# Cross-attention stage: reordered value projections at the start, and a rewritten last trip and drain after the context loop

A Trainium2 kernel in Tile, reviewed for correctness before it was run.

## The reference

~~~python
import numpy as np
import jax
import jax.numpy as jnp
def _softmax(x, axis=-1):
    return jax.nn.softmax(x, axis=axis)
def _gelu(x):
    return jax.nn.gelu(x, approximate=True)
def _silu(x):
    return jax.nn.silu(x)
def _sigmoid(x):
    return jax.nn.sigmoid(x)
def _layernorm(x, axis=-1, eps=1e-05):
    m = jnp.mean(x, axis=axis, keepdims=True)
    v = jnp.var(x, axis=axis, keepdims=True)
    return (x - m) / jnp.sqrt(v + eps)
def _scatter_add(tgt, idx, src, axis=0):
    return tgt.at[idx].add(src)
def _segment_sum(src, seg, n):
    return jax.ops.segment_sum(src, seg, n)
kernel_name = 'mk_perceiver_d1_seqx_r2_40a6de'
def setup_inputs(seed: int=0):
    np.random.seed(seed)
    _w = jnp.asarray
    def _rec_inputs():
        import jax
        import jax.numpy as jnp
        _rk = jax.random.key(seed)
        x = -0.0002928 + 1 * jax.random.normal(jax.random.fold_in(_rk, 1), (4, 128, 512), jnp.float32)
        _lenS = 128 - jax.random.randint(jax.random.fold_in(_rk, 7), (4,), 0, max(1, 128 // 4) + 1, jnp.int32)
        _lenS2 = 2048 - jax.random.randint(jax.random.fold_in(_rk, 8), (4,), 0, max(1, 2048 // 4) + 1, jnp.int32)
        _ctx_1024P = jax.random.normal(jax.random.fold_in(_rk, 11), (4, 16, 512), jnp.float32)
        _ctx_1024c = jax.random.dirichlet(jax.random.fold_in(_rk, 511), 0.3 * jnp.ones((16,), jnp.float32), (4, 2048))
        _ctx_1024t = jnp.einsum('bsk,bkd->bsd', _ctx_1024c, _ctx_1024P)
        _ctx_1024t = _ctx_1024t * jax.lax.rsqrt(jnp.mean(jnp.square(_ctx_1024t)) + 1e-12) * 0.953939
        ctx_1024 = -1.39393e-06 + 0.999914 * (_ctx_1024t + 0.3 * jax.random.normal(jax.random.fold_in(_rk, 611), (4, 2048, 512), jnp.float32))
        return (x, ctx_1024)
    x, ctx_1024 = _rec_inputs()
    def _L0_xattn_setup():
        import jax, jax.numpy as jnp
        import numpy as np
        B, S, D, H = (2, 1024, 512, 16)
        DK = D // H
        key = jax.random.key(seed)
        ks = jax.random.split(key, 11)
        s = 1.0 / np.sqrt(D)
        w = lambda k: jax.random.normal(k, (D, D), jnp.float32) * s
        b = lambda k: jax.random.normal(k, (D,), jnp.float32) * s
        return {'query': jax.random.normal(ks[0], (B, S, D), jnp.float32), 'key': jax.random.normal(ks[1], (B, S, D), jnp.float32), 'value': jax.random.normal(ks[2], (B, S, D), jnp.float32), 'Wq': w(ks[3]), 'bq': b(ks[4]), 'Wk': w(ks[5]), 'bk': b(ks[6]), 'Wv': w(ks[7]), 'bv': b(ks[8]), 'Wo': w(ks[9]), 'bo': b(ks[10])}
    _L0_xattn_all = _L0_xattn_setup()
    _L0_xattn_in = {k: v for k, v in _L0_xattn_all.items() if k in ('Wq', 'bq', 'Wk', 'bk', 'Wv', 'bv', 'Wo', 'bo')}
    del _L0_xattn_all
    def _L0_attn_setup():
        import jax, jax.numpy as jnp
        import numpy as np
        N_HEADS = 16
        MAX_DIST = 64
        key = jax.random.key(seed)
        ks = jax.random.split(key, 7)
        B, S, D = (16, 256, 512)
        hd = D // N_HEADS
        num_rel = 2 * MAX_DIST + 1
        s = 0.02
        return {'x': jax.random.normal(ks[0], (B, S, D), dtype=jnp.float32), 'Wq': jax.random.normal(ks[1], (D, D), dtype=jnp.float32) * s, 'Wk': jax.random.normal(ks[2], (D, D), dtype=jnp.float32) * s, 'Wv': jax.random.normal(ks[3], (D, D), dtype=jnp.float32) * s, 'Eq': jax.random.normal(ks[4], (num_rel, hd), dtype=jnp.float32) * s, 'Ek': jax.random.normal(ks[5], (num_rel, hd), dtype=jnp.float32) * s, 'Ev': jax.random.normal(ks[6], (num_rel, hd), dtype=jnp.float32) * s}
    _L0_attn_all = _L0_attn_setup()
    _L0_attn_in = {k: v for k, v in _L0_attn_all.items() if k in ('Wq', 'Wk', 'Wv', 'Eq', 'Ek', 'Ev')}
    del _L0_attn_all
    def _L0_ffn_setup():
        import jax, jax.numpy as jnp
        import numpy as np
        import math
        DIM = 512
        NUM_HEADS = 16
        SHARED_HEADS = 1
        ROUTED_HEADS = 3
        HEAD_DIM = DIM // NUM_HEADS
        B, N = (2, 1024)
        key = jax.random.key(seed)
        ks = jax.random.split(key, 16)
        s = 1.0 / math.sqrt(DIM)
        inp = {'x': jax.random.normal(ks[0], (B, N, DIM), dtype=jnp.float32), 'Wq': jax.random.uniform(ks[1], (DIM, DIM), minval=-s, maxval=s), 'bq': jax.random.uniform(ks[2], (DIM,), minval=-s, maxval=s), 'Wk': jax.random.uniform(ks[3], (DIM, DIM), minval=-s, maxval=s), 'bk': jax.random.uniform(ks[4], (DIM,), minval=-s, maxval=s), 'Wv': jax.random.uniform(ks[5], (DIM, DIM), minval=-s, maxval=s), 'bv': jax.random.uniform(ks[6], (DIM,), minval=-s, maxval=s), 'Wp': jax.random.uniform(ks[7], (DIM, DIM), minval=-s, maxval=s), 'bp': jax.random.uniform(ks[8], (DIM,), minval=-s, maxval=s), 'Wr': jax.random.uniform(ks[9], (NUM_HEADS - SHARED_HEADS, DIM), minval=-s, maxval=s), 'br': jax.random.uniform(ks[10], (NUM_HEADS - SHARED_HEADS,), minval=-s, maxval=s), 'Ws': jax.random.uniform(ks[11], (2, DIM), minval=-s, maxval=s), 'bs': jax.random.uniform(ks[12], (2,), minval=-s, maxval=s), 'temperature': jnp.full((NUM_HEADS, 1, 1), float(np.log(np.expm1(1.0 / 0.24))), dtype=jnp.float32), 'query_embedding': 0.02 * jax.random.normal(ks[13], (NUM_HEADS, 1, HEAD_DIM), dtype=jnp.float32)}
        return inp
    _L0_ffn_all = _L0_ffn_setup()
    _L0_ffn_in = {k: v for k, v in _L0_ffn_all.items() if k in ('Wq', 'bq', 'Wk', 'bk', 'Wv', 'bv', 'Wp', 'bp', 'Wr', 'br', 'Ws', 'bs', 'temperature', 'query_embedding')}
    del _L0_ffn_all
    return {'x': x, 'ctx_1024': ctx_1024, 'L0_xattn_Wq': _L0_xattn_in['Wq'], 'L0_xattn_bq': _L0_xattn_in['bq'], 'L0_xattn_Wk': _L0_xattn_in['Wk'], 'L0_xattn_bk': _L0_xattn_in['bk'], 'L0_xattn_Wv': _L0_xattn_in['Wv'], 'L0_xattn_bv': _L0_xattn_in['bv'], 'L0_xattn_Wo': _L0_xattn_in['Wo'], 'L0_xattn_bo': _L0_xattn_in['bo'], 'L0_attn_Wq': _L0_attn_in['Wq'], 'L0_attn_Wk': _L0_attn_in['Wk'], 'L0_attn_Wv': _L0_attn_in['Wv'], 'L0_attn_Eq': _L0_attn_in['Eq'], 'L0_attn_Ek': _L0_attn_in['Ek'], 'L0_attn_Ev': _L0_attn_in['Ev'], 'L0_ffn_Wq': _L0_ffn_in['Wq'], 'L0_ffn_bq': _L0_ffn_in['bq'], 'L0_ffn_Wk': _L0_ffn_in['Wk'], 'L0_ffn_bk': _L0_ffn_in['bk'], 'L0_ffn_Wv': _L0_ffn_in['Wv'], 'L0_ffn_bv': _L0_ffn_in['bv'], 'L0_ffn_Wp': _L0_ffn_in['Wp'], 'L0_ffn_bp': _L0_ffn_in['bp'], 'L0_ffn_Wr': _L0_ffn_in['Wr'], 'L0_ffn_br': _L0_ffn_in['br'], 'L0_ffn_Ws': _L0_ffn_in['Ws'], 'L0_ffn_bs': _L0_ffn_in['bs'], 'L0_ffn_temperature': _L0_ffn_in['temperature'], 'L0_ffn_query_embedding': _L0_ffn_in['query_embedding']}
def reference(x, ctx_1024, L0_xattn_Wq, L0_xattn_bq, L0_xattn_Wk, L0_xattn_bk, L0_xattn_Wv, L0_xattn_bv, L0_xattn_Wo, L0_xattn_bo, L0_attn_Wq, L0_attn_Wk, L0_attn_Wv, L0_attn_Eq, L0_attn_Ek, L0_attn_Ev, L0_ffn_Wq, L0_ffn_bq, L0_ffn_Wk, L0_ffn_bk, L0_ffn_Wv, L0_ffn_bv, L0_ffn_Wp, L0_ffn_bp, L0_ffn_Wr, L0_ffn_br, L0_ffn_Ws, L0_ffn_bs, L0_ffn_temperature, L0_ffn_query_embedding):
    import jax
    import jax.numpy as jnp
    def _L0_xattn_ref(query, key, value, Wq, bq, Wk, bk, Wv, bv, Wo, bo):
        import jax, jax.numpy as jnp
        import numpy as np
        B, S, D, H = (2, 1024, 512, 16)
        DK = D // H
        Bq, Sq, _ = query.shape
        Sk = key.shape[1]
        q = (query @ Wq + bq).reshape(Bq, Sq, H, DK)
        k = (key @ Wk + bk).reshape(Bq, Sk, H, DK)
        v = (value @ Wv + bv).reshape(Bq, Sk, H, DK)
        scores = jnp.einsum('bqhd,bkhd->hbqk', q, k) / np.sqrt(DK)
        attn = jax.nn.softmax(scores.reshape(H * Bq, Sq, Sk), axis=0).reshape(H, Bq, Sq, Sk)
        out = jnp.einsum('hbqk,bkhd->bqhd', attn, v).reshape(Bq, Sq, H * DK)
        return out @ Wo + bo
    def _L0_attn_ref(x, Wq, Wk, Wv, Eq, Ek, Ev):
        import jax, jax.numpy as jnp
        import numpy as np
        N_HEADS = 16
        MAX_DIST = 64
        B, S, D = x.shape
        H = N_HEADS
        hd = D // H
        r = jnp.arange(S)
        rel = jnp.clip(r[:, None] - r[None, :], -MAX_DIST, MAX_DIST) + MAX_DIST
        def proj(W):
            return jnp.einsum('bsd,de->bse', x, W).reshape(B, S, H, hd).transpose(0, 2, 1, 3)
        q, k, v = (proj(Wq), proj(Wk), proj(Wv))
        a_q = Eq[rel]
        a_k = Ek[rel]
        a_v = Ev[rel]
        content = jnp.einsum('bhld,bhmd->bhlm', q, k)
        rel_k = jnp.einsum('bhld,lmd->bhlm', q, a_k)
        rel_q = jnp.einsum('bhmd,lmd->bhlm', k, a_q)
        pos_pos = jnp.einsum('lmd,lmd->lm', a_q, a_k)
        scale = 1.0 / hd ** 0.5
        logits = (content + rel_k + rel_q + pos_pos) * scale
        attn = jax.nn.softmax(logits, axis=-1)
        out = jnp.einsum('bhlm,bhmd->bhld', attn, v) + jnp.einsum('bhlm,lmd->bhld', attn, a_v)
        return out.transpose(0, 2, 1, 3).reshape(B, S, D)
    def _L0_ffn_ref(x, Wq, bq, Wk, bk, Wv, bv, Wp, bp, Wr, br, Ws, bs, temperature, query_embedding):
        import jax, jax.numpy as jnp
        import numpy as np
        import math
        DIM = 512
        NUM_HEADS = 16
        SHARED_HEADS = 1
        ROUTED_HEADS = 3
        HEAD_DIM = DIM // NUM_HEADS
        B, N = (2, 1024)
        Bsz, Nn, C = x.shape
        H, hd = (NUM_HEADS, HEAD_DIM)
        def heads(W, b):
            y = x @ W.T + b
            return y.reshape(Bsz, Nn, H, hd).transpose(0, 2, 1, 3)
        q = heads(Wq, bq)
        k = heads(Wk, bk)
        v = heads(Wv, bv)
        q_norm = q / jnp.linalg.norm(q, axis=-1, keepdims=True)
        q_scaled = (q_norm + query_embedding[None]) * jax.nn.softplus(temperature)[None]
        attn = jnp.einsum('bhqd,bhkd->bhqk', q_scaled, k) / math.sqrt(hd)
        attn = jax.nn.softmax(attn, axis=-1)
        h = jnp.einsum('bhqk,bhkd->bhqd', attn, v)
        h = h.transpose(0, 2, 1, 3).reshape(Bsz, Nn, C)
        gates = jax.nn.softmax(h @ Wr.T + br, axis=-1)
        _, idx = jax.lax.top_k(gates, ROUTED_HEADS)
        mask = jax.nn.one_hot(idx, H - SHARED_HEADS, dtype=gates.dtype).sum(axis=-2)
        routed_gates = gates * mask * ROUTED_HEADS
        sw = jax.nn.softmax(h @ Ws.T + bs, axis=-1)
        shared_gates = sw * SHARED_HEADS
        weight_0 = sw * 2.0
        shared_gates = weight_0[..., 0:1] * shared_gates
        routed_gates = weight_0[..., 1:2] * routed_gates
        masked_gates = jnp.concatenate([shared_gates, routed_gates], axis=-1)
        out = h * masked_gates.sum(axis=-1, keepdims=True)
        return out @ Wp.T + bp
    x = x + _L0_xattn_ref(_layernorm(x, axis=-1), ctx_1024, ctx_1024, L0_xattn_Wq, L0_xattn_bq, L0_xattn_Wk, L0_xattn_bk, L0_xattn_Wv, L0_xattn_bv, L0_xattn_Wo, L0_xattn_bo)
    x = x + _L0_attn_ref(_layernorm(x, axis=-1), L0_attn_Wq, L0_attn_Wk, L0_attn_Wv, L0_attn_Eq, L0_attn_Ek, L0_attn_Ev)
    x = x + _L0_ffn_ref(_layernorm(x, axis=-1), L0_ffn_Wq, L0_ffn_bq, L0_ffn_Wk, L0_ffn_bk, L0_ffn_Wv, L0_ffn_bv, L0_ffn_Wp, L0_ffn_bp, L0_ffn_Wr, L0_ffn_br, L0_ffn_Ws, L0_ffn_bs, L0_ffn_temperature, L0_ffn_query_embedding)
    return x
_drawn_inputs = setup_inputs
def setup_inputs(seed=0):
    import zlib
    import numpy as np
    out = dict(_drawn_inputs(seed))
    spreads = {'L0_ffn_temperature': (4.151041507720947, 0.6)}
    factors = {'L0_xattn_bo': 24.718,
     'L0_attn_Wq': 8.0,
     'L0_attn_Wk': 8.0,
     'L0_attn_Wv': 2.979,
     'L0_attn_Eq': 64.0,
     'L0_attn_Ek': 64.0,
     'L0_attn_Ev': 64.0,
     'L0_ffn_Wq': 138.682,
     'L0_ffn_bq': 200.0,
     'L0_ffn_Wk': 26.143,
     'L0_ffn_bk': 200.0,
     'L0_ffn_bv': 28.361,
     'L0_ffn_bp': 45.671,
     'L0_ffn_Wr': 200.0,
     'L0_ffn_br': 200.0,
     'L0_ffn_Ws': 8.0,
     'L0_ffn_bs': 200.0,
     'L0_ffn_query_embedding': 89.801}
    for name, (base, spread) in spreads.items():
        noise = np.random.default_rng([zlib.crc32(name.encode()), seed]).standard_normal(out[name].shape)
        drawn = base * np.exp(spread * noise) if base else spread * noise
        out[name] = jnp.asarray(drawn.astype(out[name].dtype))
    for name, factor in factors.items():
        out[name] = (out[name] * factor).astype(out[name].dtype)
    return out
~~~

## The kernel before

This version passed the check below.

Parts that the change does not touch are left out, as marked.

~~~python
import math
from contextlib import ExitStack
import concourse.bass as bass
import concourse.tile as tile
from concourse import mybir
from concourse.masks import make_identity
from concourse._compat import with_exitstack
F32 = mybir.dt.float32
AF = mybir.ActivationFunctionType
ALU = mybir.AluOpType
AX = mybir.AxisListType
@with_exitstack
def perceiver_layer(ctx: ExitStack, tc: tile.TileContext, a: dict, out: bass.AP):
    nc = tc.nc
    P = 128
    B, T, D = a["x"].shape
    H = 16
    HD = D // H
    C = D // P
    NH = P // HD
    NK = a["ctxT"].shape[0]
    NF = H * B
    SCALE = 1.0 / math.sqrt(HD)
    PSUM = bass.MemoryType.PSUM
    const = ctx.enter_context(tc.tile_pool(name="const", bufs=1))
    wpool = ctx.enter_context(tc.tile_pool(name="w", bufs=3))
    xpool = ctx.enter_context(tc.tile_pool(name="x", bufs=1))
    tpool = ctx.enter_context(tc.tile_pool(name="xT", bufs=1))
    tmp = ctx.enter_context(tc.tile_pool(name="tmp", bufs=4))
    small = ctx.enter_context(tc.tile_pool(name="small", bufs=2))
    dram = ctx.enter_context(tc.tile_pool(name="dram", bufs=1, space=bass.MemoryType.DRAM))
    def load_w(name, eng):
        w = wpool.tile([P, C, D], F32, tag="w", name=f"w_{name}")
        eng.dma_start(out=w, in_=a[name].rearrange("(c p) o -> p c o", p=P))
        return w
    def load_const(name, shape, src, pool=const):
        t = pool.tile(shape, F32, tag=name, name=name)
        nc.gpsimd.dma_start(out=t, in_=src)
        return t
    def load_row(name, n, pool=const):
        return load_const(f"row_{name}", [P, n], a[name].partition_broadcast(P), pool)
    s1 = ctx.enter_context(ExitStack())
    ctp = s1.enter_context(tc.tile_pool(name="s1_ct", bufs=3))
    cts = {}
    def load_ctx(n):
        cts[n] = ctp.tile([P, C, B * T], F32, tag="ct", name=f"ct{n}")
        return cts[n]
    wk = wpool.tile([P, C, D], F32, tag="w", name="w_xattn_Wk")
    load_ctx(0)
    for k in range(C):
        nc.sync.dma_start(out=cts[0][:, k, :], in_=a["ctxT"][0, :, k, :])
        nc.scalar.dma_start(out=wk[:, k, :], in_=a["xattn_Wk"][k * P : (k + 1) * P, :])
    bk = load_const("bk", [P, C], a["xattn_bk"])
    bq = load_const("bq", [P, C], a["xattn_bq"])
    x1 = xpool.tile([P, B, D], F32, tag="x", name="x1")
    for b in range(B):
        nc.sync.dma_start(out=x1[:, b, :], in_=a["x"][b])
    wv = load_w("xattn_Wv", nc.scalar)
    wq = load_w("xattn_Wq", nc.sync)
    bv_row = load_row("xattn_bv", D)
    nc.sync.dma_start(out=load_ctx(1), in_=a["ctxT"][1])
    ident = const.tile([P, P], F32, tag="ident", name="ident")
    make_identity(nc, ident)
    eps = const.tile([P, 1], F32, tag="eps", name="eps")
    nc.gpsimd.memset(eps, 1e-5)
    temp = load_row("ffn_temperature", H)
    sp = const.tile([P, H], F32, tag="sp", name="sp")
    def softplus():
        spa = small.tile([P, H], F32, tag="spa", name="spa")
# ... lines 70 to 78 left out
    NJ = T // NG4
    pos = const.tile([P, T], F32, tag="pos", name="pos")
    pos_dram = dram.tile([1, 2 * T], F32, tag="pos_dram", name="pos_dram")
    def position_table(rel, bank, tabk0, tabq):
        ones = rel.tile([HD, 1], F32, tag="ones", name="ones")
        nc.gpsimd.memset(ones, 1.0)
        flip = rel.tile([P, T], F32, tag="flip", name="flip")
# ... lines 86 to 97 left out
        yield
        ps = bank("pps")
        nc.tensor.matmul(ps[0:1, 0 : 2 * T], lhsT=ones, rhs=tabk0, start=True, stop=True)
        prow = rel.tile([1, 2 * T], F32, tag="prow", name="prow")
        nc.scalar.copy(prow, ps[0:1, 0 : 2 * T])
        nc.sync.dma_start(out=pos_dram, in_=prow)
        posr = rel.tile([P, T], F32, tag="posr", name="posr")
        nc.sync.dma_start(out=posr, in_=bass.AP(pos_dram.tensor, pos_dram.offset, [[1, P], [1, T]]))
        yield
        ps = bank("pflip")[:, 0:T]
        nc.tensor.matmul(ps, lhsT=posr, rhs=flip, start=True, stop=True)
        nc.scalar.copy(pos, ps)
        yield
    def layernorm_T(src, pool, n, before=None):
        st = small.tile([P, B, 6], F32, tag="st", name=f"st{n}")
        mv = small.tile([P, B, 2], F32, tag="mv", name=f"mv{n}")
        rstd = small.tile([P, B], F32, tag="rstd", name=f"rstd{n}")
        nmr = small.tile([P, B], F32, tag="nmr", name=f"nmr{n}")
        xT = tpool.tile([P, C, B * T], F32, tag="xT", name=f"xT{n}")
        xn = {}
        def statistics(b):
            nc.vector.bn_stats(st[:, b, :], src[b])
            nc.vector.bn_aggr(mv[:, b, :], st[:, b, :])
        def root(bs):
            nc.scalar.activation(rstd[:, bs], mv[:, bs, 1], AF.Sqrt, bias=eps)
        def normalised(b):
            xn[b] = tmp.tile([P, D], F32, tag="xn", name=f"xn{n}_{b}")
            nc.vector.tensor_scalar(xn[b], src[b], mv[:, b, 0:1], rstd[:, b : b + 1], ALU.subtract, ALU.mult)
        def normalised_act(b):
            xn[b] = tmp.tile([P, D], F32, tag="xn", name=f"xn{n}_{b}")
            nc.scalar.activation(xn[b], src[b], AF.Identity, bias=nmr[:, b : b + 1], scale=rstd[:, b : b + 1])
        def turned(b, eng=nc.scalar.copy):
            transpose_to(xT[:, :, b * T : (b + 1) * T], xn[b], pool, f"xT{n}_{b}", eng)
        if before:
            for b in range(B):
                statistics(b)
            root(slice(0, B))
            nc.vector.reciprocal(rstd, rstd)
            for b in range(B):
                normalised(b)
            before()
            for b in range(B):
                turned(b)
        else:
            first, second = slice(0, 2), slice(2, 4)
            statistics(0)
            statistics(1)
            root(first)
            statistics(2)
            nc.vector.reciprocal(rstd[:, first], rstd[:, first])
            nc.vector.scalar_tensor_tensor(
                nmr[:, first], in0=mv[:, first, 0], scalar=-1.0, in1=rstd[:, first], op0=ALU.mult, op1=ALU.mult
            )
# ... lines 151 to 161 left out
            for b in range(B):
                nc.scalar.copy(x1[:, b, :], src[b])
        return xT
    def transpose_to(dst, src, pool, n, eng=nc.scalar.copy):
        ps = pool.tile([P, C * P], F32, tag="ps", name=f"ps_{n}")
        for c in range(C):
            nc.tensor.transpose(ps[:, c * P : (c + 1) * P], src[:, c * P : (c + 1) * P], ident)
        eng(dst, ps.rearrange("p (c t) -> p c t", c=C))
    def project_T(ps, w, src, c):
        for k in range(C):
            nc.tensor.matmul(
                ps, lhsT=w[:, k, c * P : (c + 1) * P], rhs=src[:, k, :], start=(k == 0), stop=(k == C - 1)
            )
    def project(ps, w, src, b):
        for k in range(C):
            nc.tensor.matmul(
                ps, lhsT=src[:, k, b * T : (b + 1) * T], rhs=w[:, k, :], start=(k == 0), stop=(k == C - 1)
            )
    with s1:
        big = s1.enter_context(tc.tile_pool(name="s1", bufs=1))
        ktp = s1.enter_context(tc.tile_pool(name="s1_kt", bufs=4))
        vp = s1.enter_context(tc.tile_pool(name="s1_v", bufs=9))
        sc = s1.enter_context(tc.tile_pool(name="s1_sc", bufs=10))
        red = s1.enter_context(tc.tile_pool(name="s1_red", bufs=1))
        ps_g = s1.enter_context(tc.tile_pool(name="s1_ps", bufs=2, space=PSUM))
        ps_s = s1.enter_context(tc.tile_pool(name="s1_ps_s", bufs=2, space=PSUM))
        ps_o = s1.enter_context(tc.tile_pool(name="s1_ps_o", bufs=1, space=PSUM))
        ps_m = s1.enter_context(tc.tile_pool(name="s1_ps_m", bufs=1, space=PSUM))
        s1.enter_context(tc.manual_schedule())
        def bank(n):
            return ps_g.tile([P, 512], F32, tag="ps", name=f"ps_{n}")
        def banks(n):
            ts = [ps_s.tile([P, 2, 512], F32, tag="pss", name=f"ps4_{n}_{k}") for k in range(2)]
            return [t[:, k, :] for t in ts for k in range(2)], [t.rearrange("p i f -> p (i f)") for t in ts]
        HALF = NH * B * T // 2
        stat = ps_m.tile([P, 4, T], F32, tag="stat", name="stat")
        kT, v, sg, pss, mxs, sms, zs = {}, {}, {}, {}, {}, {}, {}
        def keys(n, c):
            ps = bank(f"k{n}_{c}")
            project_T(ps, wk, cts[n], c)
            keys_out(n, c, ps)
        def keys_out(n, c, ps):
            kT[n, c] = ktp.tile([P, B * T], F32, tag="kT", name=f"kT{n}_{c}")
            nc.scalar.activation(kT[n, c], ps, AF.Identity, bias=bk[:, c : c + 1])
        def values(n, b):
            v[n, b] = vp.tile([P, D], F32, tag="v", name=f"v{n}_{b}")
            ps = bank(f"v{n}_{b}")
            project(ps, wv, cts[n], b)
            nc.scalar.copy(v[n, b], ps)
            nc.gpsimd.tensor_tensor(v[n, b], v[n, b], bv_row, ALU.add)
        def scores(n, c):
            ps, pss[n, c] = banks(f"s{n}_{c}")
            for b in range(B):
                cols = slice(b * T, (b + 1) * T)
                for i in range(NH):
                    rows = slice(i * HD, (i + 1) * HD)
                    nc.tensor.matmul(
                        ps[i][:, cols], lhsT=kT[n, c][rows, cols], rhs=qT[rows, c, cols], start=True, stop=True
                    )
            sg[n, c] = sc.tile([P, NH * B * T], F32, tag="sg", name=f"sg{n}_{c}")
            if n < 2:
                for k in (1, 0):
                    scores_out(n, c, k)
                    largest_of(n, c, 1 - k)
            else:
                for k in (1, 0):
                    scores_out(n, c, k)
        def scores_out(n, c, k):
            nc.scalar.copy(sg[n, c][:, k * HALF : (k + 1) * HALF], pss[n, c][k])
        def largest_of(n, c, k):
            if c == 0 and k == 0:
                mxs[n] = red.tile([P, HALF], F32, tag="mx", name=f"mx{n}")
                nc.vector.tensor_tensor(mxs[n], sg[n, c][:, HALF:], pss[n, c][0], ALU.max)
            elif c:
                nc.vector.tensor_tensor(mxs[n], mxs[n], pss[n, c][k], ALU.max)
        def largest(n, c):
            if n >= 2:
                largest_of(n, c, 0)
                largest_of(n, c, 1)
        def fold_tail(eng, t, out, op):
            w = HALF // 2
            while w > T:
                eng.tensor_tensor(t[:, 0:w], t[:, 0:w], t[:, w : 2 * w], op)
                w //= 2
            eng.tensor_tensor(out, t[:, 0:w], t[:, w : 2 * w], op)
        def largest_tail(n):
# ... lines 248 to 250 left out
        def over(n, c, row, op):
            g = sg[n, c].rearrange("p (f q) -> p f q", q=T)
            nc.vector.tensor_tensor(g, g, stat[:, row, :].unsqueeze(1).to_broadcast([P, NH * B, T]), op)
        def shifted(n, c):
            over(n, c, n % 2, ALU.subtract)
        def scaled(n, c):
            over(n, c, 2 + n % 2, ALU.mult)
        def exponentials_of(n, c):
            nc.scalar.activation(sg[n, c], sg[n, c], AF.Exp, scale=SCALE)
        def fold(eng, t, g, first):
            if first:
                eng.tensor_tensor(t, g[:, 0:HALF], g[:, HALF:], ALU.add)
            else:
                eng.tensor_tensor(t, t, g[:, 0:HALF], ALU.add)
                eng.tensor_tensor(t, t, g[:, HALF:], ALU.add)
        def total(n, c):
            if c == 0:
                sms[n] = red.tile([P, HALF], F32, tag="sm", name=f"sm{n}")
            fold(nc.gpsimd, sms[n], sg[n, c], c == 0)
        def half_total(n, c):
            nc.gpsimd.tensor_tensor(sms[n], sms[n], sg[n, c][:, 0:HALF], ALU.add)
        def total_tail(eng, n):
            zs[n] = small.tile([P, T], F32, tag="z", name=f"z{n}")
            fold_tail(eng, sms[n], zs[n], ALU.add)
        def inverse(n):
            nc.vector.reciprocal(stat[:, 2 + n % 2, :], zs[n])
        pso = {}
        def attend(n, c, ps=None, onto=False):
            if ps is None:
                ps = ps_o.tile([P, B * T], F32, tag="pso", name=f"pso{n}_{c}")
            pso[n, c] = ps
            for b in range(B):
                for i in range(NH):
                    h = c * NH + i
                    f = i * B + b
                    nc.tensor.matmul(
                        ps[i * HD : (i + 1) * HD, b * T : (b + 1) * T],
                        lhsT=v[n, b][:, h * HD : (h + 1) * HD],
                        rhs=sg[n, c][:, f * T : (f + 1) * T],
                        start=(b == 0 and not onto),
                        stop=True,
                        skip_group_check=True,
                    )
        def accumulate(n, c):
            if n == 0:
                nc.vector.tensor_copy(acc[:, c, :], pso[n, c])
            else:
                nc.vector.tensor_tensor(acc[:, c, :], pso[n, c], acc[:, c, :], ALU.add)
        warm = const.tile([P, P], F32, tag="warm", name="warm")
        nc.vector.memset(warm, 0.0)
        ps = ps_o.tile([P, B * T], F32, tag="pso", name="warm_ps")[:, 0:P]
# ... lines 302 to 304 left out
        nc.scalar.activation(small.tile([P, 1], F32, tag="rt", name="rt0"), eps, AF.Sqrt)
        ps, _ = banks("k0")
        for k in range(C):
            for c in range(C):
                nc.tensor.matmul(
                    ps[c],
                    lhsT=wk[:, k, c * P : (c + 1) * P],
                    rhs=cts[0][:, k, :],
                    start=(k == 0),
                    stop=(k == C - 1),
                )
        for c in range(C):
            keys_out(0, c, ps[c])
        xT = layernorm_T([x1[:, b, :] for b in range(B)], ps_g, 0, before=lambda: values(0, 0))
        bo_row = load_row("xattn_bo", D)
        tabk0 = load_const("tabk0", [HD, 2 * T], a["tabk0"])
        tabq = load_const("tabq", [P, 2 * T], a["tabq"])
        tabk = load_const("tabk", [P, 2 * T], a["tabk"])
        fbk = load_const("fbk", [P, C], a["ffn_bk"])
        qT = big.tile([P, C, B * T], F32, tag="qT", name="qT")
        for c in range(C):
            ps = bank(f"q{c}")
            project_T(ps, wq, xT, c)
            nc.scalar.activation(qT[:, c, :], ps, AF.Identity, bias=bq[:, c : c + 1])
        nc.scalar.activation(small.tile([P, 1], F32, tag="rt", name="rt1"), eps, AF.Exp)
        position = position_table(big, bank, tabk0, tabq)
        next(position)
        wo = load_w("xattn_Wo", nc.scalar)
        acc = tpool.tile([P, C, B * T], F32, tag="xT", name="acc")
        done = None
        for n in range(NK):
            if 0 < n < NK - 1:
                nc.sync.dma_start(out=load_ctx(n + 1), in_=a["ctxT"][n + 1])
            for c in range(C):
                ahead = (n, c + 1) if c + 1 < C else (n + 1, 0)
                if ahead[0] == NK:
                    values(NK - 1, 0)
                elif ahead[0]:
                    keys(*ahead)
                if n:
                    if c == 0:
                        largest_tail(n - 1)
                    shifted(n - 1, c)
                    if n > 1:
                        exponentials_of(n - 1, c)
                        total(n - 1, c)
                if n > 1:
                    values(n - 1, c)
                elif n == 0 and c + 1 < C:
                    values(0, c + 1)
                if done:
                    attend(*done)
                scores(n, c)
                if n == 0 and c == 0:
                    next(position)
                if n == 0 and c == C - 2:
                    for b in range(B):
                        nc.gpsimd.tensor_tensor(x1[:, b, :], x1[:, b, :], bo_row, ALU.add)
                if n == 1:
                    exponentials_of(0, c)
                    total(0, c)
                    if c == 0:
                        next(position)
                if n and c == C - 1:
                    total_tail(nc.gpsimd, n - 1)
                if n >= 2:
                    if c == 0:
                        inverse(n - 2)
                    scaled(n - 2, c)
                    if done:
                        accumulate(*done)
                    done = n - 2, c
                largest(n, c)
        m, n = NK - 2, NK - 1
        attend(*done)
        largest_tail(n)
        values(n, 1)
        shifted(n, 0)
        exponentials_of(n, 0)
        total(n, 0)
        accumulate(*done)
        values(n, 2)
        shifted(n, 1)
        exponentials_of(n, 1)
        total(n, 1)
        shifted(n, 2)
        exponentials_of(n, 2)
        values(n, 3)
        half_total(n, 2)
        shifted(n, 3)
        exponentials_of(n, 3)
        inverse(m)
        scaled(m, 0)
        scaled(m, 1)
        out_ps, _ = banks("out")
        for b in range(B):
            nc.tensor.matmul(out_ps[b], lhsT=ident, rhs=x1[:, b, :], start=True, stop=False)
        ps_sum = bank("sum")
        def sum_up(t, start, stop):
            parts = t.shape[1] // (B * T)
            for k in range(parts):
                nc.tensor.matmul(
                    ps_sum,
                    lhsT=ident,
                    rhs=t[:, k * B * T : (k + 1) * B * T],
                    start=(start and k == 0),
                    stop=(stop and k == parts - 1),
                )
        sum_up(sg[n, 2][:, HALF:], True, False)
        sum_up(sg[n, 3], False, False)
        sum_up(sms[n], False, True)
        attend(m, 0)
        attend(m, 1, bank("m1"))
        scaled(m, 2)
        zs[n] = small.tile([P, T], F32, tag="z", name=f"z{n}")
        nc.vector.tensor_reduce(zs[n], ps_sum.rearrange("p (b q) -> p q b", b=B), axis=AX.X, op=ALU.add)
        inverse(n)
        attend(m, 2, bank("m2"))
        def project_out(k, bs=range(B)):
            for b in bs:
                nc.tensor.matmul(
                    out_ps[b],
                    lhsT=acc[:, k, b * T : (b + 1) * T],
                    rhs=wo[:, k, :],
                    start=False,
                    stop=(k == C - 1),
                )
        scaled(n, 0)
        attend(n, 0, pso[m, 0], True)
        accumulate(n, 0)
        scaled(n, 1)
        project_out(0, range(B - 1))
        attend(n, 1, pso[m, 1], True)
        project_out(0, range(B - 1, B))
        accumulate(n, 1)
        scaled(n, 2)
        project_out(1, range(B - 1))
        attend(n, 2, pso[m, 2], True)
        scaled(m, 3)
        project_out(1, range(B - 1, B))
        accumulate(n, 2)
        scaled(n, 3)
        project_out(2, range(B - 1))
        attend(m, 3)
        attend(n, 3, pso[m, 3], True)
        project_out(2, range(B - 1, B))
        accumulate(n, 3)
        nc.scalar.activation(small.tile([P, 1], F32, tag="rt", name="rt"), eps, AF.Sqrt)
        project_out(3)
        xT = layernorm_T(out_ps, ps_g, 1)
    awq = load_w("attn_Wq", nc.sync)
    awk = load_w("attn_Wk", nc.sync)
    awv = load_w("attn_Wv", nc.sync)
    with ExitStack() as s2:
        big = s2.enter_context(tc.tile_pool(name="s2", bufs=1))
        one = s2.enter_context(tc.tile_pool(name="s2_one", bufs=1))
        s2.enter_context(tc.manual_schedule())
        s2_loop = s2.enter_context(ExitStack())
        ps1 = s2.enter_context(tc.tile_pool(name="s2_ps", bufs=3, space=PSUM))
        psz = s2.enter_context(tc.tile_pool(name="s2_psz", bufs=1, space=PSUM))
        ps4 = s2_loop.enter_context(tc.tile_pool(name="s2_ps4", bufs=2, space=PSUM))
        def bank(n):
            return ps1.tile([P, 512], F32, tag="ps", name=f"s2_{n}")
        def bank_z(n):
            return psz.tile([P, 512], F32, tag="psz", name=f"s2_{n}")
        def banks(n):
            ts = [ps4.tile([P, 2, 512], F32, tag="ps4", name=f"s2_{n}_{k}") for k in range(2)]
            return [t[:, k, :] for t in ts for k in range(2)], ts
        qT = one.tile([P, C, B * T], F32, tag="qT", name="qT2")
        kT = one.tile([P, C, B * T], F32, tag="kT", name="kT2")
        z = big.tile([P, 2, NJ, NF], F32, tag="z", name="z")
        def spread(src, n):
            for g in range(NG4):
                for i in range(NH):
                    from_ = src[i * HD : (i + 1) * HD].rearrange("p c (b g j) -> p g j c b", b=B, g=NG4)
                    to = z[g * HD : (g + 1) * HD, n].rearrange("p j (c i b) -> p i j c b", i=NH, b=B)
                    (nc.scalar.copy if (g * NH + i) % 5 in (1, 3) else nc.vector.tensor_copy)(to[:, i], from_[:, g])
        rk = big.tile([P, NF, T], F32, tag="rk", name="rk")
        lg = big.tile([P, NF, T], F32, tag="lg", name="lg")
# ... lines 484 to 496 left out
        def positions(g, n):
            return slice(g * NJ + n * J8, g * NJ + (n + 1) * J8)
        def relative_k(n):
            ps, _ = banks(f"rk{n}")
# ... lines 501 to 503 left out
        def relative_q(n):
            ps = [bank(f"lg{n}_{g}") for g in range(3)] + [bank_z(f"lg{n}_3")]
            by_position(tabq, 1, n * J8, ps)
            for g in range(NG4):
# ... lines 508 to 514 left out
        v = one.tile([P, B, D], F32, tag="v", name="v2")
        def values(b):
            ps = bank(f"v{b}")
            project(ps, awv, xT, b)
            nc.scalar.copy(v[:, b, :], ps)
        ps, _ = banks("q")
        for c in range(C):
            project_T(ps[c - 2], awq, xT, c)
            (nc.scalar.mul if c % 2 else nc.vector.tensor_scalar_mul)(qT[:, c, :], ps[c - 2], SCALE)
        spread(qT, 0)
        for c in range(C):
            ps = bank(f"k{c}") if c < 3 else bank_z("k3")
            project_T(ps, awk, xT, c)
            (nc.scalar.copy if c % 2 else nc.vector.tensor_copy)(kT[:, c, :], ps)
        spread(kT, 1)
        values(0)
        values(1)
        relative_k(0)
        relative_q(0)
        values(2)
        relative_k(1)
        relative_q(1)
        values(3)
        relative_k(2)
        relative_q(2)
        relative_k(3)
        relative_q(3)
        ev_win = big.tile([P, T, HD], F32, tag="z", name="ev_win")
# ... lines 543 to 546 left out
        eT = big.tile([P, NF, T], F32, tag="eT", name="eT2")
        nm = one.tile([P, NF], F32, tag="nm", name="nm2")
        rs = one.tile([P, NF], F32, tag="rs", name="rs2")
        def logits(c):
            ps, _ = banks(f"l{c}")
            for i in range(NH):
                for b in range(B):
                    nc.tensor.matmul(
# ... lines 555 to 558 left out
                        start=(b == 0),
                        stop=False,
                        skip_group_check=True,
                    )
            for b in range(B):
                cols = slice(b * T, (b + 1) * T)
                for i in range(NH):
                    rows = slice(i * HD, (i + 1) * HD)
                    nc.tensor.matmul(
                        ps[i][:, cols],
                        lhsT=qT[rows, c, cols],
                        rhs=kT[rows, c, cols],
                        start=False,
                        stop=True,
                        skip_group_check=True,
                    )
            return ps
        def of_head(c, i):
            return slice((c * NH + i) * B, (c * NH + i + 1) * B)
        def join(c, ps):
            for i in range(NH):
# ... lines 580 to 583 left out
        def largest(c, i):
            fs = of_head(c, i)
            nc.vector.tensor_reduce(nm[:, fs], lg[:, fs, :], axis=AX.X, op=ALU.max, negate=True)
        def exponentials_of(c, i):
            fs = of_head(c, i)
            for f in range(fs.start, fs.stop):
# ... lines 590 to 598 left out
        def transposed(c, i):
            ps = bank(f"t{c}_{i}")
            fs = of_head(c, i)
            for b in range(B):
                nc.tensor.transpose(ps[:, b * T : (b + 1) * T], lg[:, fs.start + b, :], ident)
            (nc.scalar.copy if i >= 2 else nc.vector.tensor_copy)(
                eT[:, fs, :], ps.rearrange("p (b l) -> p b l", b=B)
            )
        oT = one.tile([P, C, B, T], F32, tag="qT", name="oT2")
        def attend(c, eng):
            ps = bank_z(f"o{c}") if c % 2 else bank(f"o{c}")
            for b in range(B):
                nc.tensor.matmul(
                    ps[:, b * T : (b + 1) * T],
                    lhsT=x1[:, b, c * P : (c + 1) * P],
                    rhs=ident,
                    is_transpose=True,
                    start=(b == 0),
                    stop=False,
                    skip_group_check=True,
                )
            for b in range(B):
                for i in range(NH):
                    h = c * NH + i
                    nc.tensor.matmul(
                        ps[i * HD : (i + 1) * HD, b * T : (b + 1) * T],
                        lhsT=v[:, b, h * HD : (h + 1) * HD],
                        rhs=eT[:, h * B + b, :],
                        start=False,
                        stop=True,
                        skip_group_check=True,
# ... lines 630 to 635 left out
        for c in range(C):
            if c + 1 < C:
                ps = logits(c + 1)
            for i in range(NH):
                exponentials_of(c, i)
            if c + 1 < C:
                join(c + 1, ps)
# ... lines 643 to 649 left out
        psq = s2.enter_context(tc.tile_pool(name="s2_psq", bufs=4, space=PSUM))
        def bank_q(n):
            return psq.tile([P, 512], F32, tag="psq", name=f"s2_{n}")
        nc.scalar.activation(small.tile([P, 1], F32, tag="rt", name="rt2"), eps, AF.Sqrt)
        attend(0, nc.vector.tensor_copy)
        attend(1, nc.vector.tensor_copy)
        for i in range(NH):
            transposed(C - 1, i)
            if i == 1:
                attend(2, nc.vector.tensor_copy)
        oev = one.tile([P, C * B, NG4, J8], F32, tag="kT", name="oev")
        by_8 = oT.rearrange("p c b (g n j) -> p (c b) g n j", g=NG4, j=J8)
        for n in range(NJ // J8):
# ... lines 663 to 674 left out
            if n == 0:
                attend(C - 1, nc.vector.tensor_copy)
            for g in range(NG4):
                from_ = ps[g * HD : (g + 1) * HD].rearrange("p j (c i b) -> p i c b j", i=NH, b=B)
                for i in range(NH):
                    rows = slice(i * HD, (i + 1) * HD)
                    if n % 2:
                        to = oT[rows, :, :, g * NJ + n * J8 : g * NJ + (n + 1) * J8]
                        nc.vector.tensor_tensor(to, from_[:, i], to, ALU.add)
                    else:
                        nc.scalar.copy(
                            oev[rows].rearrange("p (c b) g j -> p c b g j", b=B)[:, :, :, g, :], from_[:, i]
# ... lines 687 to 690 left out
        for b in range(B):
            for c in range(C):
                nc.tensor.transpose(out_ps[b][:, c * P : (c + 1) * P], oT[:, c, b, :], ident)
        xT = layernorm_T(out_ps, ps1, 2)
    fwq = load_w("ffn_WqT", nc.sync)
    fwk = load_w("ffn_WkT", nc.sync)
    fwv = load_w("ffn_WvT", nc.sync)
    fwp = load_w("ffn_WpT", nc.sync)
    with ExitStack() as s3:
        one = s3.enter_context(tc.tile_pool(name="s3_one", bufs=1))
        psl = s3.enter_context(tc.tile_pool(name="s3_psl", bufs=4, space=PSUM))
        psg = s3.enter_context(tc.tile_pool(name="s3_ps", bufs=4, space=PSUM))
        s3.enter_context(tc.manual_schedule())
        def bank(n):
            return psg.tile([P, 512], F32, tag="ps", name=f"s3_{n}")
        def bank_l(n):
            return psl.tile([P, 512], F32, tag="psl", name=f"s3_{n}")
# ... lines 708 to 712 left out
        wrs = one.tile([P, C, HD], F32, tag="wrs", name="wrs")
        nc.gpsimd.memset(wrs, 0.0)
        nc.gpsimd.dma_start(out=wrs[:, :, 0 : H + 1], in_=a["ffn_Wrs"])
        def by_head(t):
            return t.rearrange("p (h d) -> p h d", d=HD)
        def over_d(t):
            return t.unsqueeze(2).to_broadcast([P, H, HD])
        nc.gpsimd.tensor_tensor(by_head(qe_row), by_head(qe_row), over_d(sp), ALU.mult)
        q = one.tile([P, B, D], F32, tag="q", name="q3")
        ss = one.tile([P, B, H], F32, tag="ss", name="ss3")
        def queries(b):
            ps = bank_l(f"q{b}")
            project(ps, fwq, xT, b)
            nc.vector.tensor_tensor(q[:, b, :], ps, fbq_row, ALU.add)
            sq = tmp.tile([P, D], F32, tag="xn", name=f"sq{b}")
            nc.scalar.activation(sq, q[:, b, :], AF.Square)
            return sq
        def lengths(b, sq):
            nc.vector.tensor_reduce(ss[:, b, :], by_head(sq), axis=AX.X, op=ALU.add)
# ... lines 732 to 738 left out
        qT = one.tile([P, C, B * T], F32, tag="qT", name="qT3")
        kT = one.tile([P, C, B * T], F32, tag="kT", name="kT3")
        v = one.tile([P, B, D], F32, tag="v", name="v3")
        def keys(c):
            ps = bank(f"k{c}")
            project_T(ps, fwk, xT, c)
            nc.vector.tensor_scalar(kT[:, c, :], ps, fbk[:, c : c + 1], None, ALU.add)
        def values(b):
            ps = bank(f"v{b}")
            project(ps, fwv, xT, b)
            nc.vector.tensor_tensor(v[:, b, :], ps, fbv_row, ALU.add)
        def queries_turned(c):
            ps = bank(f"qT{c}")
            for b in range(B):
                nc.tensor.transpose(ps[:, b * T : (b + 1) * T], q[:, b, c * P : (c + 1) * P], ident)
            nc.scalar.copy(qT[:, c, :], ps)
        e = one.tile([P, NF, T], F32, tag="e", name="e3")
        eT = one.tile([P, NF, T], F32, tag="eT", name="eT3")
        nm = one.tile([P, NF], F32, tag="nm", name="nm3")
        rs = one.tile([P, NF], F32, tag="rs", name="rs3")
        pss = {}
        def of_head(c, i):
            return slice((c * NH + i) * B, (c * NH + i + 1) * B)
        def logits(c):
            pss[c] = [bank_l(f"l{c}_{i}") for i in range(NH)]
            for b in range(B):
                cols = slice(b * T, (b + 1) * T)
                for i in range(NH):
# ... lines 767 to 769 left out
                    )
        def exponentials_of(c):
            for i in range(NH):
                fs = of_head(c, i)
# ... lines 774 to 790 left out
        def turned(c, i, ps):
            fs = of_head(c, i)
            for b in range(B):
                nc.tensor.transpose(ps[:, b * T : (b + 1) * T], e[:, fs.start + b, :], ident)
            (nc.vector.tensor_copy if i < 2 else nc.scalar.copy)(eT[:, fs, :], ps.rearrange("p (b l) -> p b l", b=B))
        oT = one.tile([P, C, B * T], F32, tag="oT", name="oT3")
        def attend(c, eng):
            ps = bank(f"o{c}")
            for b in range(B):
                for i in range(NH):
# ... lines 801 to 815 left out
        nc.scalar.activation(small.tile([P, 1], F32, tag="rt", name="rt3"), eps, AF.Exp)
# ... lines 817 to 820 left out
        logits(0)
        exponentials_of(0)
        keys(2)
        softmax(0, 0)
        values(0)
        for i in range(1, NH):
            softmax(0, i)
        for c in range(1, C):
            logits(c)
            exponentials_of(c)
            if c == 1:
                keys(3)
            softmax(c, 0)
            values(c)
            for i in range(NH):
                turned(c - 1, i, bank(f"t{c - 1}_{i}"))
                if 0 < i:
                    softmax(c, i)
        for b in range(B):
            nc.gpsimd.tensor_tensor(x1[:, b, :], x1[:, b, :], fbp_row, ALU.add)
        NG = H - 1
        gps = psl.tile([P, T], F32, tag="psl", name="s3_gT")
        def gates(k):
            for b in range(B):
# ... lines 845 to 851 left out
                )
        attend(0, nc.vector.tensor_copy)
        attend(1, nc.vector.tensor_copy)
        attend(2, nc.vector.tensor_copy)
        for i in range(NH):
            turned(C - 1, i, bank(f"t{C - 1}_{i}"))
        for k in range(C - 1):
            gates(k)
        attend(C - 1, nc.scalar.copy)
        def project_out(ps, b, ks):
            for k in ks:
# ... lines 863 to 868 left out
        gT = one.tile([P, T], F32, tag="gT", name="gT")
# ... lines 870 to 873 left out
        TOP = H + 1
        g = one.tile([P, B, TOP + 8], F32, tag="g", name="g")
# ... lines 876 to 883 left out
        m = one.tile([P, 2, B], F32, tag="gm", name="gm")
        z = one.tile([P, 2, B], F32, tag="gz", name="gz")
# ... lines 886 to 896 left out
        gate = one.tile([P, B], F32, tag="gate", name="gate")
        both = one.tile([P, B], F32, tag="both", name="both")
# ... lines 899 to 912 left out
        for b in range(B):
# ... lines 914 to 916 left out
            y = tmp.tile([P, D], F32, tag="xn", name=f"y{b}")
# ... lines 918 to 921 left out
def kernel(**inputs):
# ... lines 923 to 926 left out
    P = 128
# ... lines 928 to 941 left out
    T = i["x"].shape[1]
# ... lines 943 to 961 left out
    for n, v in sent.items():
        arrays[f"in_{n}"] = v = np.ascontiguousarray(v)
        args[n] = nc.dram_tensor(f"in_{n}", v.shape, mybir.dt.from_np(v.dtype), kind="ExternalInput").ap()
    out = nc.dram_tensor("out_0", i["x"].shape, F32, kind="ExternalOutput").ap()
# ... lines 966 to 970 left out
~~~

## The change

The change tries to shorten the two ends of the pipelined cross-attention loop. At the start, the first value projection goes into the otherwise idle `pso` bank and is evacuated after the layer-norm transposes. The second projection follows it, and the last position-table step moves from trip (1, 0) to trip (0, 2). At the end, the last trip skips its scaling and accumulation, so the final chunk's subtract and exponential passes start at once. The leftover chunk's scale, attend and accumulate are then woven into the tail, and more of the last softmax sum moves to TensorE.

~~~diff
--- before.py
+++ after.py
@@ -107,9 +107,9 @@
         ps = bank("pflip")[:, 0:T]
         nc.tensor.matmul(ps, lhsT=posr, rhs=flip, start=True, stop=True)
         nc.scalar.copy(pos, ps)
         yield
-    def layernorm_T(src, pool, n, before=None):
+    def layernorm_T(src, pool, n, before=None, after=None):
         st = small.tile([P, B, 6], F32, tag="st", name=f"st{n}")
         mv = small.tile([P, B, 2], F32, tag="mv", name=f"mv{n}")
         rstd = small.tile([P, B], F32, tag="rstd", name=f"rstd{n}")
         nmr = small.tile([P, B], F32, tag="nmr", name=f"nmr{n}")
@@ -137,8 +137,9 @@
                 normalised(b)
             before()
             for b in range(B):
                 turned(b)
+            after()
         else:
             first, second = slice(0, 2), slice(2, 4)
             statistics(0)
             statistics(1)
@@ -202,12 +203,15 @@
             keys_out(n, c, ps)
         def keys_out(n, c, ps):
             kT[n, c] = ktp.tile([P, B * T], F32, tag="kT", name=f"kT{n}_{c}")
             nc.scalar.activation(kT[n, c], ps, AF.Identity, bias=bk[:, c : c + 1])
-        def values(n, b):
+        def values(n, b, ps=None):
+            values_out(n, b, values_into(n, b, bank(f"v{n}_{b}") if ps is None else ps))
+        def values_into(n, b, ps):
+            project(ps, wv, cts[n], b)
+            return ps
+        def values_out(n, b, ps):
             v[n, b] = vp.tile([P, D], F32, tag="v", name=f"v{n}_{b}")
-            ps = bank(f"v{n}_{b}")
-            project(ps, wv, cts[n], b)
             nc.scalar.copy(v[n, b], ps)
             nc.gpsimd.tensor_tensor(v[n, b], v[n, b], bv_row, ALU.add)
         def scores(n, c):
             ps, pss[n, c] = banks(f"s{n}_{c}")
@@ -218,9 +222,9 @@
                     nc.tensor.matmul(
                         ps[i][:, cols], lhsT=kT[n, c][rows, cols], rhs=qT[rows, c, cols], start=True, stop=True
                     )
             sg[n, c] = sc.tile([P, NH * B * T], F32, tag="sg", name=f"sg{n}_{c}")
-            if n < 2:
+            if n < 2 or (n, c) == (NK - 1, C - 1):
                 for k in (1, 0):
                     scores_out(n, c, k)
                     largest_of(n, c, 1 - k)
             else:
@@ -234,9 +238,9 @@
                 nc.vector.tensor_tensor(mxs[n], sg[n, c][:, HALF:], pss[n, c][0], ALU.max)
             elif c:
                 nc.vector.tensor_tensor(mxs[n], mxs[n], pss[n, c][k], ALU.max)
         def largest(n, c):
-            if n >= 2:
+            if n >= 2 and (n, c) != (NK - 1, C - 1):
                 largest_of(n, c, 0)
                 largest_of(n, c, 1)
         def fold_tail(eng, t, out, op):
             w = HALF // 2
@@ -314,9 +318,16 @@
                     stop=(k == C - 1),
                 )
         for c in range(C):
             keys_out(0, c, ps[c])
-        xT = layernorm_T([x1[:, b, :] for b in range(B)], ps_g, 0, before=lambda: values(0, 0))
+        ps = ps_o.tile([P, B * T], F32, tag="pso", name="ps_v0_0")
+        xT = layernorm_T(
+            [x1[:, b, :] for b in range(B)],
+            ps_g,
+            0,
+            before=lambda: values_into(0, 0, ps),
+            after=lambda: (values_out(0, 0, ps), values(0, 1)),
+        )
         bo_row = load_row("xattn_bo", D)
         tabk0 = load_const("tabk0", [HD, 2 * T], a["tabk0"])
         tabq = load_const("tabq", [P, 2 * T], a["tabq"])
         tabk = load_const("tabk", [P, 2 * T], a["tabk"])
@@ -349,54 +360,47 @@
                         exponentials_of(n - 1, c)
                         total(n - 1, c)
                 if n > 1:
                     values(n - 1, c)
-                elif n == 0 and c + 1 < C:
-                    values(0, c + 1)
+                elif n == 0 and c + 2 < C:
+                    values(0, c + 2)
                 if done:
                     attend(*done)
                 scores(n, c)
                 if n == 0 and c == 0:
                     next(position)
                 if n == 0 and c == C - 2:
+                    next(position)
                     for b in range(B):
                         nc.gpsimd.tensor_tensor(x1[:, b, :], x1[:, b, :], bo_row, ALU.add)
                 if n == 1:
                     exponentials_of(0, c)
                     total(0, c)
-                    if c == 0:
-                        next(position)
                 if n and c == C - 1:
                     total_tail(nc.gpsimd, n - 1)
                 if n >= 2:
                     if c == 0:
                         inverse(n - 2)
+                    if (n, c) == (NK - 1, C - 1):
+                        break
                     scaled(n - 2, c)
                     if done:
                         accumulate(*done)
                     done = n - 2, c
                 largest(n, c)
-        m, n = NK - 2, NK - 1
-        attend(*done)
+        l, m, n = NK - 3, NK - 2, NK - 1
         largest_tail(n)
-        values(n, 1)
-        shifted(n, 0)
-        exponentials_of(n, 0)
-        total(n, 0)
+        for c in range(C):
+            shifted(n, c)
+            exponentials_of(n, c)
+            if c < 2:
+                total(n, c)
+            if c + 1 < C:
+                values(n, c + 1)
+        scaled(l, C - 1)
         accumulate(*done)
-        values(n, 2)
-        shifted(n, 1)
-        exponentials_of(n, 1)
-        total(n, 1)
-        shifted(n, 2)
-        exponentials_of(n, 2)
-        values(n, 3)
-        half_total(n, 2)
-        shifted(n, 3)
-        exponentials_of(n, 3)
         inverse(m)
         scaled(m, 0)
-        scaled(m, 1)
         out_ps, _ = banks("out")
         for b in range(B):
             nc.tensor.matmul(out_ps[b], lhsT=ident, rhs=x1[:, b, :], start=True, stop=False)
         ps_sum = bank("sum")
@@ -409,18 +413,19 @@
                     rhs=t[:, k * B * T : (k + 1) * B * T],
                     start=(start and k == 0),
                     stop=(stop and k == parts - 1),
                 )
-        sum_up(sg[n, 2][:, HALF:], True, False)
+        sum_up(sg[n, 2], True, False)
         sum_up(sg[n, 3], False, False)
         sum_up(sms[n], False, True)
-        attend(m, 0)
-        attend(m, 1, bank("m1"))
+        attend(l, C - 1)
+        attend(m, 0, bank("m0"))
+        scaled(m, 1)
         scaled(m, 2)
         zs[n] = small.tile([P, T], F32, tag="z", name=f"z{n}")
         nc.vector.tensor_reduce(zs[n], ps_sum.rearrange("p (b q) -> p q b", b=B), axis=AX.X, op=ALU.add)
         inverse(n)
-        attend(m, 2, bank("m2"))
+        attend(m, 1, bank("m1"))
         def project_out(k, bs=range(B)):
             for b in bs:
                 nc.tensor.matmul(
                     out_ps[b],
@@ -429,11 +434,13 @@
                     start=False,
                     stop=(k == C - 1),
                 )
         scaled(n, 0)
+        accumulate(l, C - 1)
         attend(n, 0, pso[m, 0], True)
         accumulate(n, 0)
         scaled(n, 1)
+        attend(m, 2)
         project_out(0, range(B - 1))
         attend(n, 1, pso[m, 1], True)
         project_out(0, range(B - 1, B))
         accumulate(n, 1)
~~~

## The check

The check is the build for the chip, then a run in the instruction-level simulator with its race detector on. The run must end, and the outputs must be finite and agree with the reference within bounds. The ways it can end:

A. it passes
B. a data race: two accesses to the same memory (SBUF, PSUM or DRAM) that nothing orders, a PSUM bank conflict among them
C. a semaphore race: a wait that different increments can meet, or an increment or clear that is not ordered with a wait and can change what the wait sees
D. deadlock or hang: instructions wait on each other for ever, whether the build finds the cycle, the simulator stops, or the run times out
E. NaN or inf turns up in an output or on the way
F. wrong values: finite, but they differ from the reference by more than the check allows
G. a read of memory that was never written or still holds another tile's data, or an access out of bounds
H. the build refuses the kernel: no space, an operand or instruction that the hardware rules do not allow, or a check of the builder such as low-precision accumulation
I. the chip stops the program with an error

## The review, before the run

Sizes: B=4, T=128, C=4, NH=4, and ctx 2048/128 gives NK=16. So l=13, m=14, n=15 in the tail. The stage runs under `tc.manual_schedule()`, and its pool depths are sized to code order.

**Value tiles (`vp`, bufs=9): least trusted.** `attend(n, c)` reads all four `v[n, b]`, so a chunk's four tiles stay held until its `c = 3` attend.
- In steady state, trip (k, 0) calls `values(k - 1, 0)` before `attend(k - 3, 3)`. That holds 4 + 4 + 1 = 9 tiles, exactly the pool.
- Trip (15, 0) attends (12, 3), which frees `v[12, *]`.
- Trip (15, 3) runs `values(NK - 1, 0)`, `values(14, 3)`, then `attend(*done)` with done = (13, 2). Held tiles are `v[13, 0..3]`, `v[14, 0..3]` and `v[15, 0]`, which is 9 of 9.
- The new `break` leaves before `done = n - 2, c`, and the old `attend(*done)` for (13, 3) after the loop is gone. That attend is now `attend(l, C - 1)`, after the `sum_up` calls.
- The new tail loop calls `values(n, c + 1)` at c = 0. Its `nc.scalar.copy(v[n, b], ps)` for `v[15, 1]` is the first write of a tenth tile.

The only slots that could free are those of `v[13, *]`, whose last reader is the later `attend(13, 3)`.

Following the engines:
- ScalarE stops at the copy into `v[15, 1]`. Behind it are `exponentials_of(15, 1..3)` and the copies for `v[15, 2]` and `v[15, 3]`.
- TensorE projects (15, 1) and (15, 2) into the two `ps_g` banks. It then needs a third bank for (15, 3), and both wait for the blocked ScalarE copies.
- Even past that point, `sum_up(sg[n, 2], ...)` needs an exponential queued behind the blocked copy, and it precedes `attend(l, C - 1)` on TensorE.

ScalarE waits for TensorE and TensorE waits for ScalarE. The Trainium skill ("PSUM — Partial Sum Buffer") says ScalarE's queue is strict FIFO and matmuls start and finish in program order, so the chip cannot step around it. The old code attended (13, 3) before `values(n, 1)`, which freed four tiles. The diff does not touch `bufs=9`. Only a scheduler free to hoist `scaled(l, 3)` and its attend would escape, and manual scheduling exists to prevent that.

**Checked and found safe.**
- `ps_v0_0` in `ps_o`: one slot, after `warm_ps`. It is written in `before` and read in `after`. The next `pso` tile comes in trip (2, 1).
- The `ps` captured by the lambdas is not rebound while `layernorm_T` runs.
- Value coverage for chunk 0: b = 0, 1 in the layer norm and b = 2, 3 at c = 0, 1.
- Maxima at (15, 3): `scores` now calls `largest_of` for both halves, and `mxs[15]` exists from c = 0. Nothing is counted twice or missed.
- `position`: still three `next` calls. The DRAM bounce precedes its use.
- `sc` bufs=10: at `scores(15, 3)`, 1 + 4 + 4 = 9 tiles are held.
- Sum of chunk 15: `sms` holds c = 0, 1, and `sum_up` adds all of `sg[15, 2]` and `sg[15, 3]`. The total is right.
- `stat` rows: `scaled(l, 3)` reads row 3 before `inverse(15)` rewrites it. `inverse(14)` writes row 2.
- Tail PSUM in code order: "sum" and "m0" fill `ps_g`, and "m1" follows the reduction that frees "sum". `attend(m, 2)` follows `accumulate(l, C - 1)` in `ps_o`, and `attend(m, 3)` follows `accumulate(n, 2)`.
- `accumulate(*done)` for (13, 2) precedes the next `pso` write, and every (chunk, c) is accumulated once.

No new shape, dtype or uninitialised read appears, and the arithmetic is unchanged except for summation order.

Chances: A 6%, B 1%, C 0.5%, D 89%, E 0.5%, F 1%, G 1%, H 1%, I 0%.

Forecast: D.

## The result

The version deadlocked.

~~~text
DeadlockException: Deadlock detected!
Tile w_attn_Wk_4397 (needed by I-4398, InstDMACopy from kernel.py::34) is waiting for a slot of tag 'w' of pool 'w' (bufs=3); all of that tag's slots are held by w_attn_Wq_4395, w_xattn_Wo_308, w_xattn_Wv_97.
Tile ps_v15_3_4117 (needed by I-4118, InstMatmult from kernel.py::178) is waiting for a slot of tag 'ps' of pool 's1_ps' (bufs=2); all of that tag's slots are held by ps_v15_1_4095, ps_v15_2_4107.
Tile v15_1_4100 (needed by I-4101, InstTensorCopy from kernel.py::214) is waiting for a slot of tag 'v' of pool 's1_v' (bufs=9); all of that tag's slots are held by v13_0_3608, v13_1_3670, v13_2_3731, v13_3_3792, v14_0_3858, v14_1_3920, v14_2_3981, v14_3_4043, v15_0_4031.
If the tiles on a line above must be live at the same time, raise bufs= for their tag or give some of them another tag.
  line 973, in kernel: with tile.TileContext(nc) as tc:
~~~

## The repair

A later version passed the same check. Against the failing version:

~~~diff
--- before.py
+++ after.py
@@ -204,19 +204,22 @@
         def keys_out(n, c, ps):
             kT[n, c] = ktp.tile([P, B * T], F32, tag="kT", name=f"kT{n}_{c}")
             nc.scalar.activation(kT[n, c], ps, AF.Identity, bias=bk[:, c : c + 1])
         def values(n, b, ps=None):
             values_out(n, b, values_into(n, b, bank(f"v{n}_{b}") if ps is None else ps))
         def values_into(n, b, ps):
             project(ps, wv, cts[n], b)
             return ps
         def values_out(n, b, ps):
-            v[n, b] = vp.tile([P, D], F32, tag="v", name=f"v{n}_{b}")
+            if n == NK - 1 and b:
+                v[n, b] = tmp.tile([P, D], F32, tag="xn", name=f"v{n}_{b}")
+            else:
+                v[n, b] = vp.tile([P, D], F32, tag="v", name=f"v{n}_{b}")
             nc.scalar.copy(v[n, b], ps)
             nc.gpsimd.tensor_tensor(v[n, b], v[n, b], bv_row, ALU.add)
         def scores(n, c):
             ps, pss[n, c] = banks(f"s{n}_{c}")
             for b in range(B):
                 cols = slice(b * T, (b + 1) * T)
                 for i in range(NH):
                     rows = slice(i * HD, (i + 1) * HD)
                     nc.tensor.matmul(
~~~

## Why

**The fault.** The attend that frees chunk 13's value tiles was moved behind three new value tiles that need those slots.

**Code order.** NK = 16, so l = 13, m = 14, n = 15.
- Trip (15, 3) runs `values(NK - 1, 0)`, `values(n - 1, c)` for (14, 3), `attend(*done)` with done = (13, 2), and `scores`. It then reaches the new `break`, so `done` never becomes (13, 3).
- The waiter comes next. At c = 0 the tail loop calls `values(n, c + 1)`, and `nc.scalar.copy(v[n, b], ps)` is the first write of `v[15, 1]`.
- The release of the holders comes last. `attend(l, C - 1)`, the final reader of `v[13, 0..3]`, stands after the tail loop and the three `sum_up` calls.

When the waiter is reached, `v[13, 0..3]`, `v[14, 0..3]` and `v[15, 0]` are live, which is 9 of `bufs=9`. The message names exactly these nine as holders for `v15_1_4100`.

**The cycle.** ScalarE is stopped at the copy into `v[15, 1]`, with the copy for `v[15, 2]` behind it. Those copies are what would free `ps_v15_1` and `ps_v15_2`, the two banks of `s1_ps`. TensorE therefore stops at the projection into `ps_v15_3`, the second wait in the message. `attend(13, 3)` is behind that projection on TensorE. ScalarE waits for TensorE's attend, and TensorE waits for ScalarE's copies.

The old code set done = (13, 3) in the loop and ran `attend(*done)` before `values(n, 1)`. Four slots were free before the tenth tile was asked for.

**The `w` line is a consequence.** `w_xattn_Wv` is still held because the (15, 3) projection has not run, and `w_xattn_Wo` because `project_out` comes later still. Pools `w` and `s1_ps` are untouched by the repair, which passes.

**The repair.** `if n == NK - 1 and b:` sends `v[15, 1..3]` to `tmp`, tag "xn", which has the same [P, D] F32 shape and `bufs=4`. That leaves 4 + 4 + 1 = 9 tiles for `s1_v`, which fits.
- The earlier "xn" tiles, from `layernorm_T` number 0, were consumed by `turned` long before.
- The next ones come in `layernorm_T(out_ps, ps_g, 1)`, after the last attend that reads `v[15, *]`.

The copies can then run, the banks free, and TensorE reaches `attend(13, 3)`. This cures the fault, because the three tiles get real storage while they are live and the new order of work stays. The `else` branch keeps the old allocation for all other tiles. The diff contains nothing unrelated.

The reordered start, the `position` step and the changes to the maxima and sums are not in the repair and played no part.

**Not settled.** The message lists slots and holders, while the release points come from reading the code. Raising `s1_v` to 12, or putting chunk 13's last scale, `accumulate(*done)` for (13, 2) (which frees the one `ps_o` slot) and chunk 13's last attend back ahead of `values(n, 1)`, should also break the cycle; both are not run, and whether SBUF has room for three more tiles is not shown.

## On a chip

The build refuses the program, so nothing reaches a chip. If the same order and slots were put behind semaphores, it should hang there too: the Trainium skill ("PSUM — Partial Sum Buffer") gives ScalarE a strict FIFO queue and says matmuls start and complete in program order, so neither engine could pass its blocked instruction. That is inference from the page and the code; no chip run is shown.

## The review in hindsight

The forecast was right, and the tool confirmed it almost name for name. The step that decided it was the count at the new loop exit: "Held tiles are `v[13, 0..3]`, `v[14, 0..3]` and `v[15, 0]`, which is 9 of 9." It was followed by the observation that `attend(l, C - 1)` comes after the calls that need a tenth tile. The review also predicted the second wait, the third bank wanted for (15, 3).

It did not foresee the `w` line, a secondary wait that does not affect the verdict.

One statement was not proved: "manual scheduling exists to prevent that". No line shown defines what `tc.manual_schedule()` guarantees; the result agrees with it.

The items it listed as safe in the start and the tail are consistent with the repaired version, which passes with those lines unchanged.

## What to carry to other kernels

When a pipelined loop's last trip or drain is reordered, recount each pool at the new exit: list the live tiles, find the last reader of each, and, where the pool is full, check that some slot's last reader comes before the next first write of that tag. A pool that steady state fills exactly has no slot to spare when a release moves behind the next first write of its tag. Then follow each engine's order past the blocked instruction to see whether the releasing instruction is stuck behind another wait. In a deadlock report with several waits, look for the one whose holders are released only by later code; the others may be consequences.
